# A change to a kernel

A Trainium2 kernel in raw Bass. Each change is traced through the code before it is run; then its result is given, and at the end why.

## The inputs

From the reference program:

~~~python
kernel_name = 'mk_prb_d2_jaxref_r8_78e25d'
~~~

The reference program's inputs, by name, type and shape:

~~~text
L0_attn_x: float32 [8, 256, 256]
L0_attn_Wq: float32 [256, 256]
L0_attn_Wk: float32 [256, 256]
L0_attn_Wv: float32 [256, 256]
L0_attn_Wo: float32 [256, 256]
L0_ffn_gate_w: float32 [8, 256]
L0_ffn_shared_wg: float32 [352, 256]
L0_ffn_shared_wu: float32 [352, 256]
L0_ffn_shared_wd: float32 [256, 352]
L0_ffn_exp_wg: float32 [8, 176, 256]
L0_ffn_exp_wu: float32 [8, 176, 256]
L0_ffn_exp_wd: float32 [8, 256, 176]
L1_attn_W_d_q: float32 [85, 256]
L1_attn_b_d_q: float32 [85]
L1_attn_q_norm_g: float32 [85]
L1_attn_q_norm_b: float32 [85]
L1_attn_W_u_q: float32 [256, 85]
L1_attn_b_u_q: float32 [256]
L1_attn_W_d_kv: float32 [136, 256]
L1_attn_b_d_kv: float32 [136]
L1_attn_kv_norm_g: float32 [128]
L1_attn_kv_norm_b: float32 [128]
L1_attn_W_u_kv: float32 [384, 128]
L1_attn_b_u_kv: float32 [384]
L1_attn_W_o: float32 [256, 256]
L1_attn_b_o: float32 [256]
L1_ffn_gate_W_packed: int32 [2048, 128]
L1_ffn_gate_scales: float32 [2048, 8]
L1_ffn_up_W_packed: int32 [2048, 128]
L1_ffn_up_scales: float32 [2048, 8]
L1_ffn_down_W_packed: int32 [256, 1024]
L1_ffn_down_scales: float32 [256, 64]
~~~

## The kernel

This version passes the check below. Parts that the changes do not touch are left out, as marked.

~~~python
from contextlib import ExitStack
import concourse.bass as bass
from concourse import mybir
F32 = mybir.dt.float32
F32R = mybir.dt.float32r
BF16 = mybir.dt.bfloat16
F16 = mybir.dt.float16
I32 = mybir.dt.int32
U16 = mybir.dt.uint16
U32 = mybir.dt.uint32
ALU = mybir.AluOpType
ACT = mybir.ActivationFunctionType
AX = mybir.AxisListType
P = 128
D = 256
# ... lines 16 to 18 left out
NT = 512
G = TOKENS // NT
EPS = 1e-5
E_FF, N_EXP, SH_FF = 176, 8, 352
T0 = 3
ST_M = [128, 128, SH_FF - 256]
SU_W = SH_FF + N_EXP
HALVES, HG = 2, 2
TT = HG * NT // P
TILES = 23
PAIRS = (TILES + 1) // 2
# ... lines 30 to 49 left out
O_QKV = 3 * KD * D
# ... lines 51 to 60 left out
R_COLS = R_START + 24
ROUTE_STEPS = 31
ROUND = float(2 ** 23 + P - 1)
# ... lines 64 to 68 left out
A_O = A_UKV + 2 * D
WA_COLS = A_O + KD * D
# ... lines 71 to 76 stand in the diff
W4_AT = dict(zip((8, 10, 12, 14, 16, 18, 20, 22, 24, 26, 30, 32, 34, 36, 38, 40, 42, 44), range(6, 2 * NQ)))
W4_ORDER = (6, 7, 8, 0, 1, 9, 10, 11, 4, 5, 2, 3)
# ... lines 79 to 81 left out
def transformer_blocks(nc, xT, xtok, w0, wa, turn_w, biasc, biasv, cols, spread_c, bo, ones_c, ident_c, identb_c,
                       mask_c, ones_rows, route_c, qs4, x1s, w4s, xs0, xs1, ys0, ys1, out):
    ctx = ExitStack()
    with ctx:
        def sb(name, shape, dt, where=ctx):
            return where.enter_context(nc.sbuf_tensor(name, shape, dt))
        def sem(name):
            return ctx.enter_context(nc.semaphore(name))
        wh = sb("wh", [P, W0_COLS], F32R)
# ... lines 91 to 98 left out
        ones = sb("ones", [P, P], F32)
        epsb = sb("epsb", [P, 1], F32)
        identf = sb("identf", [P, P], F32)
        slot = sb("slot", [P, HALVES, 2, TT], I32)
        share = sb("share", [P, HALVES, 2, TT], F32)
        w_at = sb("w_at", [1, HALVES, 24], I32)
# ... lines 105 to 110 left out
        cy = ExitStack()
        yl = sb("yl", [P, KD, SEQ], F32R, cy)
# ... lines 113 to 119 stand in the diff
        xl = sb("xl", [P, KD, NT], F32R)
        act = sb("act", [P, 2, NT], F32)
# ... lines 122 to 129 left out
        c0 = ExitStack()
        cl = ExitStack()
        late = sb("late", [P, 2 * O_QKV], F32, cl)
        cl.close()
        wqh = sb("wqh", [P, O_QKV], F32R, c0)
        wql = sb("wql", [P, O_QKV], F32R, c0)
        unit = sb("unit", [P, 1], F32, c0)
        rc = sb("rc", [P, R_COLS], F32, c0)
        bx = sb("bx", [P, 4, 6], F32, c0)
        mvx = sb("mvx", [P, G, 4, 2], F32, c0)
        sdx = sb("sdx", [P, G + 1, 4], F32, c0)
        rsx = sb("rsx", [P, G, 4], F32, c0)
# ... lines 142 to 148 stand in the diff
        cv = ExitStack()
        hth = sb("hth", [P, 2, D], F32R, cv)
        htl = sb("htl", [P, 2, D], F32R, cv)
        cv.close()
        vs = sb("vs", [P, 2, NT], F32, c0)
# ... lines 154 to 156 left out
        ws = sb("ws", [P, 2, 2, QW], I32, c0)
# ... lines 158 to 208 left out
        pv = ctx.enter_context(nc.psum_tensor("pv", [P, NT], F32))
# ... lines 210 to 216 left out
        s_whi = sem("weights_hi")
# ... lines 218 to 226 left out
            sem, ("v_scaled", "kv", "kv_summed", "vhat", "vhat_hi", "vhat_split"))
        s_oproj = sem("vhat_used")
# ... lines 229 to 235 stand in the diff
                  "expert_down", "expert_rows"))
        s_yd = [sem(f"expert_rows_out{i}") for i in range(2)]
# ... lines 238 to 240 left out
        s_gu, s_act, s_h, s_hh, s_hl, s_dn = map(
# ... lines 242 to 252 left out
        s_qkv, s_vb, s_turnw, s_spread = map(sem, ("qkv", "v_biased", "rotary_in_weights", "spread_ready"))
# ... lines 254 to 281 left out
            return token_rows(g)[:, i, :]
        def logit_part(u):
# ... lines 284 to 294 stand in the diff
            return 2 * ((t + 1) % 2)
        def back_rows(c):
# ... lines 297 to 303 left out
        def turned_in(q):
# ... lines 305 to 307 left out
            if q == TILES - 2:
                return PAIRS
# ... lines 310 to 312 left out
        def pair_of(q):
            return PAIRS * (q // TILES) + q % TILES // 2
        def pair_tiles(pp):
# ... lines 316 to 322 stand in the diff
            if pp == HALVES * PAIRS - 1:
                return xn[:, 2:2 + pair_tiles(pp), :]
            b = 2 * (pp % 2)
            return rows_out[:, b:b + pair_tiles(pp), :]
        def pair_rows(dram, pp):
            a = 2 * (pp % PAIRS)
            return dram[a * P:(a + pair_tiles(pp)) * P, :].rearrange("(t p) d -> p t d", p=P)
# ... lines 330 to 374 left out
        def _(sp):
# ... lines 376 to 409 left out
            def rows_load(pp):
                h = pp // PAIRS
# ... lines 412 to 422 stand in the diff
            def clear(h):
                rows = xs_d[h].rearrange("(t p) d -> p t d", p=P)
                sp.dma_start(rows, yg[:, 0, :].unsqueeze(1).to_broadcast([P, TILES, D])).then_inc(s_fill[h], 16)
# ... lines 426 to 433 left out
            sp.dma_start(identf[:, :], ident_c).then_inc(s_ident, 16)
# ... lines 435 to 470 left out
            rows_load(0)
            rows_load(1)
# ... lines 473 to 481 stand in the diff
                    w4_out(4 + q // 7)
# ... lines 483 to 498 left out
            sp.wait_ge(s_ey, HALVES * TILES)
            for done in s_yd:
                sp.wait_ge(done, 16 * PAIRS)
# ... lines 502 to 538 left out
        def _(pe):
# ... lines 540 to 560 left out
            def back(c):
                pe.wait_ge(s_cw, c + 1)
                if c == 0:
                    pe.wait_ge(s_rt, ROUTE_STEPS * HALVES)
# ... lines 565 to 577 left out
            def turn_tokens(g):
# ... lines 579 to 583 left out
                for k in range(KD):
                    for i in range(4):
                        mm = pe.transpose(acc[:, k, i * P:(i + 1) * P], tokens(g, i)[:, k * P:(k + 1) * P], identf[:, :])
                    mm.then_inc(s_xt, 1)
# ... lines 588 to 594 stand in the diff
                                      identf[ST_M[2]:ST_M[2] + N_EXP, ST_M[2]:ST_M[2] + N_EXP])
                mm.then_inc(s_lg, 1)
            def counts(h):
                pe.wait_ge(s_rt, ROUTE_STEPS * h + 12)
# ... lines 599 to 606 stand in the diff
                if g and m == 0 and j != 1:
                    pe.wait_ge(s_h, T0 * g - (j == 0))
                if m == 1 and j == 1:
                    pe.wait_ge(s_vs, 2 * g + 1)
                if m == 1 and j == 2:
                    pe.wait_ge(s_kv, 2 * g + 1)
                xi, xo = x_parts(g)
                for k in range(KD):
                    if m == 0 and j == 0:
                        pe.wait_ge(s_xl0, KD * g + k + 1)
                    s = w0k(which * KD * D, D, k, m * P, (m + 1) * P)
                    mm = prod(ring[bank[m]][:, :], (wqh[:, s], wql[:, s]), xi[:, k, :], xo[:, k, :], k == 0, k == KD - 1)
                mm.then_inc(done, 1)
            def shared(g, t):
# ... lines 621 to 638 left out
                mm.then_inc(s_gu, 1)
# ... lines 640 to 651 left out
            def attn_out(g):
                pe.wait_ge(s_vhl, 2 * g + 2)
                pe.wait_ge(s_xl0, KD * min(g + 2, G))
                for m in range(KD):
                    for k in range(KD):
                        s = w0k(O_O, D, k, m * P, (m + 1) * P)
# ... lines 658 to 664 stand in the diff
                    pe.wait_ge(s_h, T0 * G)
# ... lines 666 to 672 stand in the diff
                                     max_val=(N_EXP - 1) * E_COLS)
            def expert_in(q, at):
# ... lines 675 to 687 left out
            def turn_gated(q):
# ... lines 689 to 693 left out
                for c in range(2):
                    mm = pe.transpose(turned_bank(q)[:, c * P:(c + 1) * P],
                                      gates[:, 2 + q % 2, c * E_CH:(c + 1) * E_CH], identf[:, :])
                mm.then_inc(s_eth, 1)
            def expert_out(q, at):
# ... lines 699 to 705 stand in the diff
                for c in range(2):
                    tok = slice(c * P, (c + 1) * P)
                    gi, go = hth[0:E_CH, q % 2, tok], htl[0:E_CH, q % 2, tok]
                    cols = bass.ds(at + (O_E + 4 * E_FF + c * D), D)
                    pe.matmul(o, gi, wh[0:E_CH, cols], start=c == 0, stop=False, skip_group_check=True)
                    pe.matmul(o, gi, wl[0:E_CH, cols], start=False, stop=False, skip_group_check=True)
                    mm = pe.matmul(o, go, wh[0:E_CH, cols], start=False, stop=c == 1, skip_group_check=True)
# ... lines 713 to 732 left out
            for g in range(G):
# ... lines 734 to 748 left out
                shared(g, 2)
                attn_out(g)
# ... lines 751 to 762 stand in the diff
                shared_down(g, 2)
            at = [None] * HALVES * TILES
            pe.wait_ge(s_rt, ROUTE_STEPS)
            at[0] = expert_at(0)
            for q in range(HALVES * TILES):
                expert_in(q, at[q])
                if q == HALVES * TILES - 1:
# ... lines 770 to 773 left out
                if q + 1 < HALVES * TILES:
                    if q + 1 == TILES:
                        pe.wait_ge(s_rt, ROUTE_STEPS * HALVES)
# ... lines 777 to 809 left out
            def up_k(nb):
# ... lines 811 to 813 left out
                for m in range(KD):
                    s = slice(A_UKV + m * P, A_UKV + (m + 1) * P)
                    o = ring[2][:, m * SEQ:(m + 1) * SEQ]
                    for part in (cth, ctl):
                        pe.matmul(o, spread[0:D_QR, :], part[0:D_QR, 0, :], start=part is cth, stop=False,
                                  skip_group_check=True)
# ... lines 820 to 831 left out
            def scores(nb, *fills):
                for j in fills:
# ... lines 834 to 847 left out
                    for n, h in enumerate(heads):
                        o = ring[j % 2][:, n * width:(n + 1) * width]
                        pe.matmul(o, qT[0:SLOT, h, i * P:(i + 1) * P], kT[0:SLOT, h, 0:width], start=True, stop=False,
                                  skip_group_check=True)
                        mm = pe.matmul(o[:, i * P:(i + 1) * P], ident[:, :], maskq[:, :], start=False, stop=True,
                                       skip_group_check=True)
# ... lines 854 to 861 left out
            def probs(nb, *fills):
                for f in fills:
                    if f == 0:
                        pe.wait_ge(s_ones, 16)
                        pe.wait_ge(s_md, 32 * (nb + 1))
                        pe.wait_ge(s_mx, 12 * nb + 12)
                    if f >= 2:
                        pe.wait_ge(s_e, 12 * nb + f - 1)
                    hg, part = f // 3, f % 3
                    kt = 0 if part < 2 else 1
                    heads = range(4 * hg + 2 * part, 4 * hg + 2 * part + 2) if kt == 0 else \
                        range(4 * hg, 4 * hg + 4)
                    width = SEQ - kt * P
                    for n, h in enumerate(heads):
                        o = ring[f % 2][:, n * width:(n + 1) * width]
                        pe.matmul(o, kT[0:SLOT + 2, h, kt * P:(kt + 1) * P], qT[0:SLOT + 2, h, kt * P:SEQ], start=True,
                                  stop=False, skip_group_check=True)
                        mm = pe.matmul(o[:, 0:P], ident[:, :], maskk[:, :], start=False, stop=True,
                                       skip_group_check=True)
                    mm.then_inc(s_sT, 1)
            def values(nb, hg):
# ... lines 883 to 893 left out
                for i in range(2):
                    for hn in range(4):
                        o = bank[:, (4 * i + hn) * 51:(4 * i + hn + 1) * 51]
                        for kt in range(i + 1):
# ... lines 898 to 902 left out
                            pe.matmul(o, ph[:, slot, col:col + P], vv, start=kt == 0, stop=False,
                                      skip_group_check=True)
                            mm = pe.matmul(o, pl[:, slot, col:col + P], vv, start=False, stop=kt == i,
                                           skip_group_check=True)
# ... lines 907 to 930 left out
            for g in range(G):
                b0, b1 = 2 * g, 2 * g + 1
                def gate1(t):
                    n = T0 * G + g * T1 + t
                    if g == 0 and t == 0:
                        pe.wait_ge(s_w4, 2 * (step_of(5) + 1))
                    elif g == 0 and t % 4 == 0:
                        pe.wait_ge(s_w4in[t // 4 - 1], 32)
                    if g == 0 and t == 4:
                        pe.wait_ge(s_w4, 4 * NQ)
                    if g == 0 and t == 0:
                        pe.wait_ge(s_yo, HALVES * PAIRS - 1)
                    if t == 9:
                        pe.wait_ge(s_vb, b1 + 1)
                    elif t == 15 and g < G - 1:
                        pe.wait_ge(s_std, g + 2)
                    elif not second_gate(t):
                        pe.wait_ge(s_act, n - second_gate(t - 1))
                    half1(g, t, 0).then_inc(s_gate, 1)
                def up1(t):
                    n = T0 * G + g * T1 + t
                    pe.wait_ge(s_h, n)
                    if g == 0 and t == 0:
                        pe.wait_ge(s_yo, HALVES * PAIRS)
                    half1(g, t, 1).then_inc(s_gu, 1)
                def down1(t):
                    if t == 0:
                        pe.wait_ge(s_res, G + g)
                    down(T0 * G + g * T1 + t, down_at(t), P, t == T1 - 1, t == 0)
                gate1(0)
                up1(0)
                turn_latents(b0)
                gate1(1)
# ... lines 964 to 973 stand in the diff
                latents(b1)
                down1(2)
# ... lines 976 to 979 left out
                gate1(4)
                scores(b0, 2, 3)
                up1(4)
# ... lines 983 to 989 left out
                gate1(5)
                scores(b0, 8, 9)
                up1(5)
                scores(b0, 10, 11)
# ... lines 994 to 1005 stand in the diff
                up1(7)
                probs(b0, 2, 3)
                down1(6)
                probs(b0, 4, 5)
                gate1(8)
                probs(b0, 6, 7)
                values(b0, 0)
# ... lines 1013 to 1020 stand in the diff
                up1(9)
                scores(b1, 0, 1)
                down1(8)
                scores(b1, 2, 3)
                turn_y(b0)
                gate1(10)
                scores(b1, 4, 5)
                up1(10)
# ... lines 1029 to 1045 left out
                probs(b1, 0, 1)
                up1(13)
                probs(b1, 2, 3)
                down1(12)
                probs(b1, 4, 5)
                gate1(14)
                probs(b1, 6, 7)
                values(b1, 0)
# ... lines 1054 to 1061 stand in the diff
                up1(15)
                down1(14)
# ... lines 1064 to 1068 left out
                down1(15)
                project(b1)
        @block.scalar
        def _(a):
# ... lines 1073 to 1075 left out
            def ln_std(n):
                a.wait_ge(s_var, n - G + 1)
# ... lines 1078 to 1083 stand in the diff
                for n in which:
                    a.wait_ge(s_stage[n % NS], 16 * (n // NS + 1))
                    if n == TURNED:
                        a.wait_ge(s_turnw, 3)
                    a.activation(pieces[n][1], staged(n), ACT.Copy).then_inc(s_whi, 1)
# ... lines 1089 to 1093 left out
            def activate(n, bank, rows, func):
                a.wait_ge(s_gu, n + 1)
# ... lines 1096 to 1108 left out
            def tokens_hi(g):
                for k in range(KD):
                    a.wait_ge(s_xt, KD * g + k + 1)
                    if g >= 2 and k == 0:
                        a.wait_ge(s_gu, T0 * (g - 1))
                    a.activation(x_parts(g)[0][:, k, :], acc[:, k, :], ACT.Copy).then_inc(s_xh0, 1)
            def logit_rows(g):
# ... lines 1116 to 1118 left out
                else:
                    a.wait_ge(s_gu, T0 * (g + 1))
# ... lines 1121 to 1123 left out
            def scores_of(h):
                a.wait_ge(s_lg, h + 1)
                if h:
                    a.wait_ge(s_rt, ROUTE_STEPS * h)
                a.activation(rt[:, 0, :], logit_bank(h)[:, 0:N_EXP * TT], ACT.Sigmoid).then_inc(s_sig, 1)
# ... lines 1129 to 1136 left out
            def rows_hi(pp):
                a.wait_ge(s_tx, pp + 1)
# ... lines 1139 to 1153 left out
            def weigh_first(c):
# ... lines 1155 to 1157 left out
                if c == 0:
                    a.wait_ge(s_rt, ROUTE_STEPS * HALVES)
                a.activation(first, first, ACT.Copy, scale=share[:, h, 0, i:i + 1]).then_inc(s_cw0, 1)
            def expert_rows(pp):
                n = pair_tiles(pp)
                a.wait_ge(s_ey, TILES * (pp // PAIRS) + 2 * (pp % PAIRS) + n)
# ... lines 1164 to 1173 left out
            weights(2)
            for g in range(G):
# ... lines 1176 to 1179 left out
                if g == 0:
                    weights(3, 4)
# ... lines 1182 to 1187 stand in the diff
                if g >= 2:
                    scales_hi((g - 2) * 2)
                for t in range(T0):
# ... lines 1191 to 1194 left out
                        logit_rows(g)
                    activate(n, ring[gate_bank(t)], ST_M[t], ACT.Silu)
# ... lines 1197 to 1210 stand in the diff
                if turned_in(q) is not None:
                    rows_hi(turned_in(q))
# ... lines 1213 to 1216 left out
                if q == 16:
                    a.wait_ge(s_disp[1], 16 * 2 * TT)
# ... lines 1219 to 1299 left out
            for g in range(G):
                b0, b1 = 2 * g, 2 * g + 1
                tile = lambda t: T0 * G + g * T1 + t
                gelu = lambda t: activate1(tile(t))
# ... lines 1304 to 1312 left out
                gelu(0)
                hi(0)
                affine_latents(b0)
                gelu(1)
# ... lines 1317 to 1325 stand in the diff
                gelu(3)
# ... lines 1327 to 1330 left out
                gelu(4)
# ... lines 1332 to 1385 left out
        def _(pool):
# ... lines 1387 to 1392 left out
            def weights(*which):
                for n in which:
                    pool.wait_ge(s_whi, n + 1)
                    low(pieces[n][2], staged(n), pieces[n][1]).then_inc(s_wlo[1], 1)
            def w4_parts(k):
# ... lines 1398 to 1401 left out
                if in_place(k):
                    pool.wait_ge(s_dn, T0 * G)
                    if at + QW > O_E + E_COLS:
                        pool.wait_ge(s_ey, TILES + 2 * N_EXP)
                    elif at + QW > O_E:
                        pool.wait_ge(s_ey, TILES + N_EXP)
# ... lines 1408 to 1413 left out
                pool.tensor_tensor(hi, w, scl_h[:, n % 2, :], ALU.mult).then_inc(s_w4, 1)
                pool.tensor_tensor(lo, w, scl(n), ALU.mult).then_inc(s_w4, 1)
            def rows_out_to(h, *tiles):
                pool.wait_ge(s_rt, ROUTE_STEPS * h + 28)
# ... lines 1418 to 1422 left out
            def rows_back(c):
                h, i = c // TT, c % TT
                if c in (0, 7):
                    for done in s_yd:
                        pool.wait_ge(done, 16 * PAIRS // 2 * (1 if c == 0 else HALVES))
# ... lines 1428 to 1432 left out
                elif c == 3:
                    pool.wait_ge(s_disp[1], 16 * 2 * TT)
# ... lines 1435 to 1491 left out
            def split_values(nb):
# ... lines 1493 to 1503 left out
                pool.tensor_tensor(part(2), vf, part(1), ALU.subtract).then_inc(s_vsp, 1)
            for g in range(G):
                n0 = T0 * G + g * T1
                b0, b1 = 2 * g, 2 * g + 1
                def probs_lo(nb, *fills):
                    for f in fills:
# ... lines 1510 to 1514 left out
                        pool.tensor_tensor(pl[:, n % NP, :], exps(n), ph[:, n % NP, :],
                                           ALU.subtract).then_inc(s_plp, 1)
# ... lines 1517 to 1544 left out
        def _(v):
            def sub(dst, src, hi):
                return v.tensor_tensor(dst, src, hi.bitcast(F32), ALU.subtract)
            def ln_centre(n):
                v.wait_ge(s_cadd, 4 * (n - G + 1))
                v.wait_ge(s_mean, n - G + 1)
                if n == G:
                    v.wait_ge(s_gu, T0 * G)
                mean = ln_bank(n).unsqueeze(1).to_broadcast([P, KD, NT])
                v.tensor_tensor(xc[:, :, :], xg(n), mean, ALU.subtract).then_inc(s_xc, 1)
# ... lines 1555 to 1559 left out
            def ln_scale(n):
                v.wait_ge(s_rstd, 4 * (n - G + 1))
                v.tensor_tensor(xc[:, :, :], xc[:, :, :], std_of(n)[:, :].unsqueeze(1).to_broadcast([P, KD, NT]),
                                ALU.mult).then_inc(s_xn, 1)
            def ln_lo(n):
                v.wait_ge(s_xh, n - G + 1)
                sub(xl[:, :, :], xc[:, :, :], xh[:, :, :]).then_inc(s_xl, 1)
            def weights(*which):
                for n in which:
                    v.wait_ge(s_whi, n + 1)
                    sub(pieces[n][2], staged(n), pieces[n][1]).then_inc(s_wlo[0], 1)
# ... lines 1571 to 1579 left out
            def token_norm(g):
# ... lines 1581 to 1583 left out
                for i in range(4):
                    v.tensor_scalar(tokens(g, i), tokens(g, i), mvx[:, g, i, 0:1], rsx[:, g, i:i + 1],
                                    ALU.subtract, ALU.mult).then_inc(s_xnn, 1)
# ... lines 1587 to 1592 left out
            ei = lambda ap: ap.rearrange("p (e i) -> p e i", i=TT)
            over_e = lambda ap: ap.unsqueeze(2).to_broadcast([P, TT, N_EXP])
            over_i = lambda ap: ap.unsqueeze(2).to_broadcast([P, N_EXP, TT])
            def choose(h, a):
# ... lines 1597 to 1603 left out
                else:
                    v.wait_ge(s_rt, n - 1)
                    v.scalar_tensor_tensor(out=ie(score), in0=first, scalar=-2.0, in1=ie(rt[:, 0, :]), op0=ALU.mult,
                                           op1=ALU.add).then_inc(s_rt, 1)
# ... lines 1608 to 1610 left out
                v.tensor_tensor(ie(rt[:, 1, :]), ie(score), over_e(best[:, a, :]), ALU.is_ge).then_inc(s_rt, 1)
                v.wait_ge(s_rt, n + 2)
                v.tensor_tensor(ie(rt[:, 2, :]), ie(rt[:, 1, :]), desc, ALU.mult).then_inc(s_rt, 1)
                v.wait_ge(s_rt, n + 3)
                v.tensor_reduce(total[:, a, :], ie(rt[:, 2, :]), AX.X, ALU.max).then_inc(s_rt, 1)
                v.wait_ge(s_rt, n + 4)
                v.tensor_tensor(ei(pick[:, a, :]).rearrange("p e i -> p i e"), ie(rt[:, 2, :]), over_e(total[:, a, :]),
                                ALU.is_equal).then_inc(s_rt, 1)
# ... lines 1619 to 1625 stand in the diff
                v.reciprocal(total[:, 1, :], total[:, 0, :]).then_inc(s_rt, 1)
                v.wait_ge(s_rt, r + 14)
                v.scalar_tensor_tensor(out=share[:, h, :, :], in0=best[:, :, :], scalar=ROUTE_SCALE,
                                       in1=total[:, 1:2, :].to_broadcast([P, 2, TT]), op0=ALU.mult,
# ... lines 1630 to 1636 stand in the diff
                v.wait_ge(s_rt, r + 16)
                v.tensor_tensor_scan(incl, rc[:, R_MASK:R_MASK + n], tot, 0.0, ALU.mult, ALU.add).then_inc(s_rt, 1)
                v.wait_ge(s_rt, r + 17)
                v.tensor_scalar(size, ei(incl)[:, :, TT - 1], ROUND, None, ALU.add).then_inc(s_rt, 1)
                v.wait_ge(s_rt, r + 18)
# ... lines 1642 to 1663 stand in the diff
                                ALU.add).then_inc(s_rt, 1)
                v.wait_ge(s_rt, r + 27)
# ... lines 1666 to 1672 stand in the diff
                v.tensor_reduce(rt[0:1, 3, 0:24], past, AX.X, ALU.add).then_inc(s_rt, 1)
                v.wait_ge(s_rt, r + 30)
                v.tensor_scalar(w_at[0:1, h, :], rt[0:1, 3, 0:24], float(N_EXP - 1), float(E_COLS), ALU.min,
                                ALU.mult).then_inc(s_rt, 1)
            def attention(g, m):
# ... lines 1678 to 1682 left out
                v.tensor_tensor(vfl[:, m, :], ring[(1, 0)[m]][:, :], vs[:, m, :], ALU.mult).then_inc(s_kv, 1)
                v.wait_ge(s_kv, n + 1)
                for b in range(NT // SEQ):
                    cols = slice(b * SEQ, (b + 1) * SEQ)
                    v.tensor_tensor_scan(kvt[:, m, cols], unit[:, :].to_broadcast([P, SEQ]), vfl[:, m, cols], 0.0,
                                         ALU.mult, ALU.add).then_inc(s_scan, 1)
                v.wait_ge(s_scan, 2 * n + 2)
                v.wait_ge(s_q, n + 1)
                v.tensor_tensor(vfl[:, m, :], ring[(2, 1)[m]][:, :], kvt[:, m, :], ALU.mult).then_inc(s_vh, 1)
# ... lines 1692 to 1695 left out
            def residual(g):
                v.wait_ge(s_dn, T0 * (g + 1))
                v.wait_ge(s_x[g % 2], 16 * (g // 2 + 1))
                v.tensor_tensor(xg(g), xg(g), acc[:, :, :], ALU.add).then_inc(s_res, 1)
# ... lines 1700 to 1703 left out
            def expert_gated(q):
# ... lines 1705 to 1707 left out
                v.tensor_tensor(gates[:, 2 + q % 2, 0:E_FF], gates[:, q % 2, 0:E_FF], ring[q % 2][:, E_FF:2 * E_FF],
                                ALU.mult).then_inc(s_eh, 1)
# ... lines 1710 to 1713 left out
            def weigh_rows(c):
# ... lines 1715 to 1717 left out
                v.scalar_tensor_tensor(out=rows[:, 1, :], in0=rows[:, 1, :], scalar=share[:, h, 1, i:i + 1],
                                       in1=rows[:, 0, :], op0=ALU.mult, op1=ALU.add).then_inc(s_cw, 1)
            def add_rows(c):
# ... lines 1721 to 1724 left out
                v.tensor_tensor(to, to, back_bank(c).rearrange("p (k t) -> p k t", k=KD),
                                ALU.add).then_inc(s_cadd, 1)
            def turn_weights():
# ... lines 1728 to 1731 left out
                v.tensor_tensor(own, own, part(1), ALU.mult).then_inc(s_turnw, 1)
                v.tensor_tensor(part(0), part(0), part(2), ALU.mult).then_inc(s_turnw, 1)
                v.wait_ge(s_turnw, 2)
                v.tensor_tensor(own, own, part(0), ALU.add).then_inc(s_turnw, 1)
# ... lines 1736 to 1743 left out
            def code_join(k):
                j, n = k % 2, k // 2
                if j == 0:
                    v.wait_ge(s_sclh, n + 1)
                    v.scalar_tensor_tensor(out=scl(n), in0=scl(n), scalar=F4_UNIT,
                                           in1=scl_h[:, n % 2, :], op0=ALU.mult, op1=ALU.subtract).then_inc(s_scll, 1)
# ... lines 1750 to 1752 left out
            def gated(n, bank, rows):
# ... lines 1754 to 1758 left out
                v.tensor_tensor(hf[0:rows, n % 2, :], act[0:rows, n % 2, :], bank[0:rows, :],
                                ALU.mult).then_inc(s_h, 1)
            v.memset(epsb[:, :], EPS).then_inc(s_prep, 1)
            v.memset(unit[:, :], 1.0).then_inc(s_prep, 1)
# ... lines 1763 to 1773 left out
            for g in range(G):
# ... lines 1775 to 1784 left out
                for t in range(T0):
# ... lines 1786 to 1789 left out
                    if g == 0 and t == 1:
                        weights(6)
                    if g == 0 and t == 2:
                        token_norm(2)
                        token_norm(3)
                    if g == 1 and t == 0:
# ... lines 1796 to 1804 stand in the diff
                    if g == 2 and t == 0:
                        owners(0)
# ... lines 1807 to 1825 left out
            def bias_latents(nb):
# ... lines 1827 to 1830 left out
                v.tensor_tensor(c[:, :, :], ring[2][:, :].rearrange("p (t n) -> p t n", t=2)[:, :, 0:C_W], both(bc[:, :]),
                                ALU.add).then_inc(s_c, 1)
# ... lines 1833 to 1879 left out
            def gated1(n):
                v.wait_ge(s_act, n + 1)
                v.wait_ge(s_gu, n + 1)
                v.tensor_tensor(hf[:, n % 2, :], hf[:, n % 2, :], pv[:, :], ALU.mult).then_inc(s_h, 1)
            def norm_latents(nb):
# ... lines 1885 to 1888 left out
                for t in range(2):
                    for w in range(2):
                        i = 2 * t + w
                        v.tensor_scalar(cn[:, t, seg[w]], c[:, t, seg[w]], mv[:, i, 0:1], crs[:, i:i + 1],
                                        ALU.subtract, ALU.mult).then_inc(s_cn, 1)
# ... lines 1894 to 1899 left out
            def turn_bias():
                v.wait_ge(s_const, 16 * 9)
                v.tensor_tensor(bqc[:, :, :], gb[:, C_BQ:C_BQ + 4].rearrange("p (i m) -> p i m", i=2),
                                gb[:, C_COS:C_COS + 4].rearrange("p (i m) -> p i m", i=2), ALU.mult).then_inc(s_turnw, 1)
                v.wait_ge(s_turnw, 4)
                v.tensor_tensor(bqc[:, 0, :], bqc[:, 0, :], bqc[:, 1, :], ALU.add).then_inc(s_turnw, 1)
            def q_rest(nb):
                v.wait_ge(s_q0, 2 * nb + 2)
                for m in range(KD):
                    v.scalar_tensor_tensor(out=qf[:, m, :], in0=ring[2][:, m * SEQ:(m + 1) * SEQ],
                                           scalar=bqc[:, 0, m:m + 1], in1=qp[:, 0, m, :], op0=ALU.add,
                                           op1=ALU.subtract).then_inc(s_qr, 1)
            def q_third(nb):
                v.wait_ge(s_q1, nb + 1)
                v.tensor_tensor(qp[:, 2, :, :], qf, qp[:, 1, :, :], ALU.subtract).then_inc(s_q2, 1)
            def k_rest(nb):
                v.wait_ge(s_k0, 2 * nb + 2)
                for m in range(KD):
                    v.scalar_tensor_tensor(out=kf[:, m, :], in0=ring[2][:, m * SEQ:(m + 1) * SEQ],
                                           scalar=gb[:, C_BK + m:C_BK + m + 1], in1=kp[:, 0, m, :], op0=ALU.add,
                                           op1=ALU.subtract).then_inc(s_kr, 1)
            def k_third(nb):
                v.wait_ge(s_k1, nb + 1)
                v.tensor_tensor(kp[:, 2, :, :], kf, kp[:, 1, :, :], ALU.subtract).then_inc(s_k2, 1)
            def bias_v(nb):
# ... lines 1925 to 1927 left out
                v.tensor_tensor(vf.rearrange("p t h d -> p t (h d)"), tiles(ring[2]), both(bv[:, :]),
                                ALU.add).then_inc(s_vb, 1)
# ... lines 1930 to 1938 left out
            def split_max(nb):
                v.wait_ge(s_mx, 12 * (nb + 1))
                v.tensor_scalar(nm[:, :, 0, :], mx[:, :, :], -1.0, None, ALU.mult).then_inc(s_nm, 1)
                v.wait_ge(s_nm, 2 * nb + 1)
                v.scalar_tensor_tensor(out=nm[:, :, 1, :], in0=mx[:, :, :], scalar=-1.0, in1=nm[:, :, 0, :],
                                       op0=ALU.mult, op1=ALU.subtract).then_inc(s_nm, 1)
            def normalize(nb, hg):
# ... lines 1946 to 1950 left out
                v.tensor_reduce(ys[:, :, :], bank, AX.X, ALU.add).then_inc(s_yst, 1)
# ... lines 1952 to 1954 left out
                v.tensor_tensor(y[:, :, 4 * hg:4 * hg + 4, :],
                                ys[:, :, 0:DH].rearrange("p (i h) d -> p i h d", i=2),
                                yr[:, :].rearrange("p (i h) -> p i h", i=2).unsqueeze(3).to_broadcast([P, 2, 4, DH]),
                                ALU.mult).then_inc(s_yn, 1)
# ... lines 1959 to 1964 left out
            def probs_lo(nb, hg):
                n = 12 * nb + 3 * hg + 2
                v.wait_ge(s_pha, 2 * (n // 3) + 2)
                v.tensor_tensor(pl[:, n % NP, :], exps(n), ph[:, n % NP, :], ALU.subtract).then_inc(s_pld, 1)
# ... lines 1969 to 1973 left out
            for g in range(G):
                b0, b1 = 2 * g, 2 * g + 1
                tile1 = lambda t: gated1(T0 * G + g * T1 + t)
# ... lines 1977 to 1979 left out
                tile1(0)
# ... lines 1981 to 1983 left out
                tile1(1)
                q_rest(b0)
# ... lines 1986 to 1993 stand in the diff
                tile1(3)
# ... lines 1995 to 2190 left out
~~~

## The check

Each version is built for the chip and then run in the instruction-level simulator with its race detector on. The run must end, and the outputs must be finite and agree with the reference within bounds. A version can fail by a data race, a semaphore race, a deadlock, NaN or inf, wrong values, a read of memory that it has not written, or a refusal by the build. The simulator fills memory that was never written with NaN and refuses most reads of bytes that still belong to an earlier tile.

## Change 1, to the kernel above

~~~diff
--- before.py
+++ after.py
@@ -71,6 +71,7 @@
 NS = 4
 STAGE = E_COLS
 EARLY, TURN_W = 13, 15
+FLIGHT = 4
 QW = 512
 NQ = 3 * MLP // QW
 F4_UNIT = 2.0 ** 14
@@ -113,7 +114,7 @@
         cy.close()
         sq = sb("sq", [P, KD, NT], F32)
         cr = ExitStack()
-        rt = sb("rt", [P, 8, N_EXP * TT], F32, cr)
+        rs = sb("rs", [P, 3, N_EXP * TT], F32, cr)
         cr.close()
         std = sb("std", [P, NT], F32)
         xh = sb("xh", [P, KD, NT], F32R)
@@ -142,7 +143,7 @@
         pick = sb("pick", [P, 2, N_EXP * TT], F32, c0)
         best = sb("best", [P, 2, TT], F32, c0)
         total = sb("total", [P, 2, TT], F32, c0)
-        filled = sb("filled", [P, 3, N_EXP], F32, c0)
+        sizes = sb("sizes", [P, N_EXP], F32, c0)
         place_f = sb("place_f", [P, 2, TT], F32, c0)
         xn = sb("xn", [P, 4, D], F32, c0)
         lgt1 = sb("lgt1", [P, NT], F32, c0)
@@ -229,7 +230,7 @@
         s_up, s_lgt, s_lg, s_sig, s_rt, s_pfx = map(
             sem, ("up_ahead", "logit_rows", "logits", "scores", "route_steps", "counts"))
         s_disp = [sem(f"rows_out{i}") for i in range(2)]
-        s_xs = [sem(f"rows_in{i}") for i in range(2)]
+        s_xs = [sem(f"rows_in{i}") for i in range(FLIGHT)]
         s_tx, s_xth, s_xtl = map(sem, ("rows_turned", "rows_hi", "rows_split"))
         s_egu, s_sil, s_eh, s_eth, s_hth, s_htl, s_ey, s_yo = map(
             sem, ("expert_gate_up", "expert_activated", "expert_gated", "expert_turned", "expert_hi", "expert_split",
@@ -284,11 +285,14 @@
             rows = slice(ST_M[2], ST_M[2] + N_EXP)
             return (lgt0, lgt1)[u][rows, :]
         def logit_bank(h):
-            return pv[:, 0:N_EXP * TT]
+            return rt[:, 0, :]
         def count_bank(h):
-            return pv[:, P:2 * P]
+            return pv[:, 2 * P:3 * P]
         def up_bank(g, t):
             return pm if t == T0 - 1 and g % HG == 1 else ring[gate_bank(t) + 1]
+        tables = pv[:, :].rearrange("p (a n) -> p a n", n=N_EXP * TT)
+        rt = tables[:, 0:4, :]
+        filled = pv[:, 3 * P:3 * P + 3 * N_EXP].rearrange("p (a e) -> p a e", e=N_EXP)
         def x_parts(g):
             return (xh, xl) if g % 2 == 0 else (xh1, xl1)
         def gate_bank(t):
@@ -316,7 +320,10 @@
             first = 2 * (pp % PAIRS)
             return min(2, TILES - first)
         xs_d, ys_d = (xs0, xs1), (ys0, ys1)
-        rows_in = late[:, 4 * D:8 * D].rearrange("p (b d) -> p b d", d=D)
+        rows_late = late[:, 4 * D:8 * D].rearrange("p (b d) -> p b d", d=D)
+        rows_xh = xh[:, :, :].rearrange("p k t -> p (k t)").bitcast(F32).rearrange("p (b d) -> p b d", d=D)
+        def rows_in(pp):
+            return (rows_xh, rows_late)[pp % FLIGHT // 2][:, 2 * (pp % 2):2 * (pp % 2) + pair_tiles(pp), :]
         rows_out = act[:, :, :].rearrange("p a (b d) -> p (a b) d", d=D)
         gates = hf[:, :, :].rearrange("p a (b d) -> p (a b) d", d=D)
         def rows_from(pp):
@@ -412,11 +419,12 @@
                 if pp % PAIRS == 0:
                     sp.wait_ge(s_disp[h], 16 * 2 * TT)
                 if pp == 0:
+                    sp.wait_ge(s_gu, T0 * (G - 1))
+                if pp == 2:
                     sp.wait_ge(s_q, 2 * G)
-                if pp >= 2:
-                    sp.wait_ge(s_tx, pp - 1)
-                b = 2 * (pp % 2)
-                sp.dma_start(rows_in[:, b:b + pair_tiles(pp), :], pair_rows(xs_d[h], pp)).then_inc(s_xs[pp % 2], 16)
+                if pp >= FLIGHT:
+                    sp.wait_ge(s_tx, pp - FLIGHT + 1)
+                sp.dma_start(rows_in(pp), pair_rows(xs_d[h], pp)).then_inc(s_xs[pp % FLIGHT], 16)
             def rows_store(pp):
                 sp.wait_ge(s_yo, pp + 1)
                 sp.dma_start(pair_rows(ys_d[pp // PAIRS], pp), rows_from(pp)).then_inc(s_yd[pp % 2], 16)
@@ -473,9 +481,11 @@
             for q in range(HALVES * TILES):
                 if q == 0:
                     rows_load(2)
+                    rows_load(3)
+                    rows_load(4)
                 turned = turned_in(q)
-                if turned is not None and turned + 2 < HALVES * PAIRS:
-                    rows_load(turned + 2)
+                if turned is not None and turned + FLIGHT < HALVES * PAIRS:
+                    rows_load(turned + FLIGHT)
                 if q >= 3 and pair_done(q - 3) is not None:
                     rows_store(pair_done(q - 3))
                 if q in (0, 7):
@@ -588,7 +598,7 @@
             def turn_logits(h):
                 pe.wait_ge(s_lgt, HG * (h + 1))
                 if h:
-                    pe.wait_ge(s_rt, 25)
+                    pe.wait_ge(s_rt, ROUTE_STEPS)
                 for i in range(TT):
                     mm = pe.transpose(logit_bank(h)[:, i * N_EXP:(i + 1) * N_EXP],
                                       logit_part(i // 4)[:, i % 4 * P:(i % 4 + 1) * P],
@@ -599,8 +609,8 @@
                 if h == 0:
                     pe.wait_ge(s_const, 32)
                 n = N_EXP * TT
-                pe.matmul(count_bank(h)[:, 0:n], rc[:, 0:P], rt[:, 4, :], start=True, stop=True, skip_group_check=True)
-                pe.matmul(count_bank(h)[:, n:2 * n], ones[:, :], rt[:, 4, :], start=True, stop=True,
+                pe.matmul(count_bank(h)[:, 0:n], rc[:, 0:P], rs[:, 0, :], start=True, stop=True, skip_group_check=True)
+                pe.matmul(count_bank(h)[:, n:2 * n], ones[:, :], rs[:, 0, :], start=True, stop=True,
                           skip_group_check=True).then_inc(s_pfx, 1)
             def qkv(g, m, j):
                 which, bank, done = ((2, (0, 3), s_v), (1, (1, 0), s_k), (0, (2, 1), s_q))[j]
@@ -658,7 +668,7 @@
                         mm = prod(acc[:, m, :], (wh[:, s], wl[:, s]), vhh[:, k, :], vhl[:, k, :], k == 0, False)
                 mm.then_inc(s_oproj, 1)
             def turn_rows(pp):
-                pe.wait_ge(s_xs[pp % 2], 16 * (pp // 2 + 1))
+                pe.wait_ge(s_xs[pp % FLIGHT], 16 * (pp // FLIGHT + 1))
                 if pp:
                     pe.wait_ge(s_xtl, pp)
                 else:
@@ -666,7 +676,7 @@
                 for t in range(pair_tiles(pp)):
                     for k in range(KD):
                         mm = pe.transpose(ring[2][:, t * D + k * P:t * D + (k + 1) * P],
-                                          rows_in[:, 2 * (pp % 2) + t, k * P:(k + 1) * P], identf[:, :])
+                                          rows_in(pp)[:, t, k * P:(k + 1) * P], identf[:, :])
                 mm.then_inc(s_tx, 1)
             def expert_at(q):
                 return pe.value_load(w_at[0:1, q // TILES, q % TILES:q % TILES + 1], min_val=LOWEST[q % TILES] * E_COLS,
@@ -699,7 +709,7 @@
                 pp, t = pair_of(q), q % TILES % 2
                 pe.wait_ge(s_htl, q + 1)
                 if pp == 1 and t == 0:
-                    pe.wait_ge(s_rt, ROUTE_STEPS + 25)
+                    pe.wait_ge(s_rt, ROUTE_STEPS * HALVES)
                 if pp >= 2 and t == 0:
                     pe.wait_ge(s_yo, pp - 1)
                 o = (pm, pv)[pp % 2][:, t * D:(t + 1) * D]
@@ -751,12 +761,12 @@
                 if g == 0:
                     pe.wait_ge(s_wlo[0], 3)
                 shared_down(g, 0)
+                if g < G - 1:
+                    qkv(g + 1, 0, 0)
                 if g % HG == 1:
                     counts(g // HG)
                 shared_down(g, 1)
-                if g < G - 1:
-                    qkv(g + 1, 0, 0)
-                else:
+                if g == G - 1:
                     for i in range(2):
                         pe.wait_ge(s_wlo[i], len([n for n in lo_of[i] if n < EARLY]))
                     turn_rows(0)
@@ -964,10 +974,10 @@
                 up1(1)
                 up_q(b0)
                 down1(0)
+                gate1(2)
                 up_k(b0)
-                gate1(2)
+                up1(2)
                 up_v(b0)
-                up1(2)
                 down1(1)
                 gate1(3)
                 up1(3)
@@ -994,12 +1004,12 @@
                 down1(4)
                 if g < G - 1:
                     pe.wait_ge(s_cadd, 4 * g + 8)
+                gate1(6)
                 turn_max(b0)
-                gate1(6)
                 up_q(b1)
                 up1(6)
+                down1(5)
                 up_k(b1)
-                down1(5)
                 gate1(7)
                 probs(b0, 0, 1)
                 up_v(b1)
@@ -1013,8 +1023,8 @@
                 up1(8)
                 probs(b0, 8, 9)
                 values(b0, 1)
+                probs(b0, 10, 11)
                 down1(7)
-                probs(b0, 10, 11)
                 values(b0, 2)
                 gate1(9)
                 values(b0, 3)
@@ -1054,8 +1064,8 @@
                 up1(14)
                 probs(b1, 8, 9)
                 values(b1, 1)
+                probs(b1, 10, 11)
                 down1(13)
-                probs(b1, 10, 11)
                 values(b1, 2)
                 gate1(15)
                 values(b1, 3)
@@ -1078,6 +1088,8 @@
                 a.activation(std_of(n)[:, :], ln_bank(n), ACT.Sqrt, bias=epsb[:, :]).then_inc(s_std, 1)
             def ln_hi(n):
                 a.wait_ge(s_xn, n - G + 1)
+                if n == G:
+                    a.wait_ge(s_tx, HALVES * PAIRS - 2)
                 a.wait_ge(s_gu, T0 * G + T1 * (n - G))
                 a.activation(xh[:, :, :], xc[:, :, :], ACT.Copy).then_inc(s_xh, 1)
             def weights(*which):
@@ -1182,6 +1194,8 @@
                 if g % HG:
                     logit_rows(g)
                 vhat_hi(g, 0)
+                if g == 1:
+                    weights(9)
                 if g % HG:
                     scores_of(g // HG)
                 vhat_hi(g, 1)
@@ -1197,14 +1211,14 @@
                     if t:
                         split_h(n - 1, ST_M[t - 1])
                     if g < 2:
-                        weights(*(((5,), (6,), (7,)), ((8,), (9,), (10,)))[g][t])
+                        weights(*(((5,), (6,), (7,)), ((8,), (10,), (11,)))[g][t])
                     if t == T0 - 1:
                         split_h(n, ST_M[t])
                 if g == 0:
                     token_std(2)
                     token_std(3)
                 if g == 1:
-                    weights(11, 12)
+                    weights(12)
             rows_hi(0)
             for q in range(HALVES * TILES):
                 expert_act(q)
@@ -1317,9 +1331,9 @@
                 hi(1)
                 q_first(b0)
                 q_second(b0)
+                gelu(2)
                 k_first(b0)
                 k_second(b0)
-                gelu(2)
                 hi(2)
                 if g < G - 1:
                     weigh_first(4 * g + 4)
@@ -1619,7 +1633,7 @@
             def shares(h):
                 r = ROUTE_STEPS * h
                 v.wait_ge(s_rt, r + 11)
-                v.tensor_tensor(rt[:, 4, :], pick[:, 0, :], pick[:, 1, :], ALU.add).then_inc(s_rt, 1)
+                v.tensor_tensor(rs[:, 0, :], pick[:, 0, :], pick[:, 1, :], ALU.add).then_inc(s_rt, 1)
                 v.scalar_tensor_tensor(out=total[:, 0, :], in0=best[:, 1, :], scalar=1e-20, in1=best[:, 0, :],
                                        op0=ALU.add, op1=ALU.add).then_inc(s_rt, 1)
                 v.wait_ge(s_rt, r + 13)
@@ -1630,7 +1644,7 @@
                                        op1=ALU.mult).then_inc(s_rt, 1)
             def offsets(h):
                 r, n = ROUTE_STEPS * h, N_EXP * TT
-                tot, incl = rt[:, 5, :], rt[:, 6, :]
+                tot, incl = rs[:, 1, :], rt[:, 0, :]
                 size, base, end = filled[:, 0, :], filled[:, 1, :], filled[:, 2, :]
                 v.wait_ge(s_pfx, h + 1)
                 v.tensor_scalar(tot, count_bank(h)[:, n:2 * n], float(D), None, ALU.mult).then_inc(s_rt, 1)
@@ -1642,22 +1656,22 @@
                 v.tensor_scalar(size.bitcast(U32), size.bitcast(U32), 0xFFFFFFFF - (P - 1), None,
                                 ALU.bitwise_and).then_inc(s_rt, 1)
                 v.wait_ge(s_rt, r + 19)
-                v.tensor_scalar(base, size, float(2 ** 23), None, ALU.subtract).then_inc(s_rt, 1)
+                v.tensor_scalar(sizes[:, :], size, float(2 ** 23), None, ALU.subtract).then_inc(s_rt, 1)
                 v.wait_ge(s_rt, r + 20)
-                v.tensor_tensor_scan(end, unit[:, :].to_broadcast([P, N_EXP]), base, 0.0, ALU.mult,
+                v.tensor_tensor_scan(end, unit[:, :].to_broadcast([P, N_EXP]), sizes[:, :], 0.0, ALU.mult,
                                      ALU.add).then_inc(s_rt, 1)
                 v.wait_ge(s_rt, r + 21)
-                v.tensor_tensor(base, end, base, ALU.subtract).then_inc(s_rt, 1)
+                v.tensor_tensor(base, end, sizes[:, :], ALU.subtract).then_inc(s_rt, 1)
             def positions(h):
                 r, n = ROUTE_STEPS * h, N_EXP * TT
-                tot, incl, dest, base = rt[:, 5, :], rt[:, 6, :], rt[:, 7, :], filled[:, 1, :]
+                tot, incl, dest, base = rs[:, 1, :], rt[:, 0, :], rs[:, 2, :], filled[:, 1, :]
                 v.tensor_tensor(dest, incl, tot, ALU.subtract).then_inc(s_rt, 1)
                 v.wait_ge(s_rt, r + 23)
                 v.tensor_tensor(dest, dest, count_bank(h)[:, 0:n], ALU.add).then_inc(s_rt, 1)
                 v.wait_ge(s_rt, r + 24)
-                v.tensor_tensor(ei(dest), ei(dest), over_i(base), ALU.add).then_inc(s_rt, 1)
+                v.tensor_tensor(ei(rt[:, 3, :]), ei(dest), over_i(base), ALU.add).then_inc(s_rt, 1)
                 v.wait_ge(s_rt, r + 25)
-                v.tensor_tensor(rt[:, 1:3, :], pick[:, :, :], rt[:, 7:8, :].to_broadcast([P, 2, n]),
+                v.tensor_tensor(rt[:, 1:3, :], pick[:, :, :], rt[:, 3:4, :].to_broadcast([P, 2, n]),
                                 ALU.mult).then_inc(s_rt, 1)
                 v.wait_ge(s_rt, r + 26)
                 v.tensor_reduce(place_f[:, :, :], rt[:, 1:3, :].rearrange("p a (e i) -> p a i e", i=TT), AX.X,
@@ -1666,7 +1680,7 @@
                 v.tensor_copy(slot[:, h, :, :], place_f[:, :, :]).then_inc(s_rt, 1)
             def owners(h):
                 r = ROUTE_STEPS * h
-                past = rt[0:1, 4:7, :].rearrange("p a b -> p (a b)").rearrange("p (j e) -> p j e", e=N_EXP)
+                past = rs[0:1, 0:3, :].rearrange("p a b -> p (a b)").rearrange("p (j e) -> p j e", e=N_EXP)
                 v.tensor_tensor(past, rc[0:1, R_START:R_START + 24].unsqueeze(2).to_broadcast([1, 24, N_EXP]),
                                 filled[0:1, 2:3, :].to_broadcast([1, 24, N_EXP]), ALU.is_ge).then_inc(s_rt, 1)
                 v.wait_ge(s_rt, r + 29)
@@ -1796,9 +1810,9 @@
                         weights(8)
                     if g == 1 and t == 1:
                         choose(0, 1)
+                    if g == 1 and t == 2:
                         shares(0)
                         weights(10)
-                    if g == 1 and t == 2:
                         offsets(0)
                         positions(0)
                         residual(1)
@@ -1986,8 +2000,8 @@
                 q_third(b0)
                 k_rest(b0)
                 k_third(b0)
+                tile1(2)
                 bias_v(b0)
-                tile1(2)
                 back0 = 4 * g + 4
                 if g < G - 1:
                     weigh_rows(back0)
~~~

### Trace

1. Hunks in order.
- `FLIGHT = 4` is new.
- `rt` [P,8,64] in SBUF becomes `rs` [P,3,64]. `filled` becomes `sizes` [P,8].
- `s_xs` grows from 2 to 4 semaphores.
- `rt` and `filled` become views of PSUM bank `pv`; `logit_bank` is now `rt[:, 0, :]` and `count_bank` moves to `pv[:, 2 * P:3 * P]`.
- `rows_in` becomes a function over `xh` and `late`.
- SP: the waits of `rows_load` and the preloads change.
- PE: the `turn_logits` wait, the `counts` operand, the `turn_rows` wait and source, the `expert_out` wait, and the place of `qkv(g+1,0,0)` against `counts`. In the second phase `gate1`, `up_k`, `down1` and `probs` are reordered.
- ACT: `ln_hi` gains a wait on `s_tx`. `weights(9)` moves ahead of the t loop, whose pieces become 8, 10, 11, then 12. `gelu(2)` moves.
- DVE: routing steps use `rs`, `rt`, `sizes` and `filled`. `shares(0)` and `weights(10)` move to t == 2. `tile1(2)` moves.

2. Layout of `pv`. TT = 2*512/128 = 8, so one table is 64 fp32. `rt` is columns 0:256, `count_bank` 256:384 and `filled` 384:408. All fit in 512 and nothing overlaps. `rs` takes 768 bytes where `rt` took 2048. `sizes` takes 32 where `filled` took 96. No space is added.

3. Does any printed Vector step now take two PSUM tensor inputs? The Trainium skill's PSUM page says the second would read as zeros.
- `size` reads `incl`, then itself. The scan to `end` reads `unit` and `sizes`, both SBUF.
- `base` reads `end` (PSUM) and `sizes` (SBUF).
- `dest` reads `incl` and `tot` (SBUF), then `dest` (SBUF) and `count_bank`.
- `rt[:, 3]` reads `dest` (SBUF) and `base`. The product reads `pick` (SBUF) and `rt[:, 3:4]`.
- `past` reads `rc` and `filled`.

Each has one PSUM input, and all outputs are 4-byte. The operands `first` and `score` in `choose` are set on omitted lines.

4. Can PE write `pv` while DVE uses it? `counts(h)` waits for `s_rt` 31h+12, which is the write of `rs[:, 0]`. DVE steps 13 to 15 touch `total`, `best` and `share` in SBUF. Step 16 waits `v.wait_ge(s_pfx, h + 1)`. `turn_logits(1)` waits for 31, the last step of `owners(0)`. `expert_out` at pp == 1 waits for 62. These close the bank overlap. Where DVE runs `owners(1)` relative to the expert loop is on omitted lines, so that wait cannot be tested for a cycle.

5. Row tiles.
- Pairs 0 and 1 lie in `xh`. `s_gu` >= T0*(G-1) = 9 covers the last use of `xh` in the first phase (g = 2, t = 2).
- Pairs 2 and 3 lie in `late` floats 1024:2048, over `wqh`/`wql`, and pair 2 waits for `s_q` 8.
- Pair 4 waits for `s_tx` 1, pair 12 for 9 and pair 23 for 20. Each is the turn of pair pp-4.
- `s_xs[pp % 4]` is waited at 16*(pp//4+1): 16 for pair 0, 64 for pair 12, 96 for pair 23.
- Preloads are 0 to 4, and turned 1 then brings 5.
- The last pairs in `xh` are 20 and 21, and `ln_hi` waits for `s_tx` 22.

All agree.

6. Does `qkv(g+1,0,0)` before `counts` and `shared_down(g,1)` make a cycle? It waits for `s_h` 3(g+1)-1, at g = 1 that is 5, the second tile of g = 1. `gate_bank(1)` is 0, so `ring[0]` is then free. `s_xl0` was already awaited in `attn_out(g)`. DVE's `shares(0)` gives step 12 and does not depend on `shared_down(1,1)`. `residual(1)` needs `s_dn` 6, but follows `offsets(0)`, which needs only `s_pfx`. No cycle appears.

7. Does the weight splitting keep its count? ACT writes the high part of a piece by `a.activation(pieces[n][1], staged(n), ACT.Copy).then_inc(s_whi, 1)`. The reader on DVE is `v.wait_ge(s_whi, n + 1)` and then `sub(pieces[n][2], staged(n), pieces[n][1])`. Count n+1 means "piece n is written" only if ACT handles the pieces in the order 0, 1, 2 and so on.

Before the change ACT's order was 5, 6, 7 in g = 0, then 8, 9, 10 in g = 1, then 11, 12. After it, g = 1 has `vhat_hi(g, 0)` and then `if g == 1: weights(9)`. Only then comes the t loop with `((8,), (10,), (11,))`. The order is 7, 9, 8, 10, 11, 12.

Values of `s_whi`: after piece 7 it is 8; after piece 9 it is 9; after piece 8 it is 10; after piece 10 it is 11.

8. Who waits for piece 8? DVE, at g == 1 and t == 0, runs `weights(8)`, which waits for `s_whi` >= 9. That value is now reached by the increment of piece 9, while `pieces[8][1]` has not been written. Pieces 10, 11 and 12 are back in step. A waiter for piece 9 needs 10, which is later than necessary and safe.

9. Does something else on DVE order it behind ACT's copy of piece 8? DVE's visible wait on ACT in this loop is `s_act` through `gated`, though its exact call line is left out. At t = 0 that would be satisfied by `activate(3)`. In ACT's loop `activate(n, ...)` stands before the `weights(*...)[g][t]` line, so even this wait ends before piece 8 is copied. `s_stage` orders only the staging DMA against ACT. The next `s_act` increment belongs to t = 1, which DVE reaches after `weights(8)`. No printed line orders ACT's write of `pieces[8][1]` before DVE's read, and the engines share no queue. The suspicion stands: a read on DVE and a write on ACT of the same `wh` bytes, unordered.

If DVE runs first it reads bytes that piece 8 has not yet filled, but the unordered pair exists on any schedule. The increments of `s_whi` all come from ACT in queue order, so the wait is met by one definite increment, the wrong one. That is a data race rather than a semaphore race.

10. Remaining moves.
- In the second phase, `up_k` behind `gate1(2)` and `gelu(2)` ahead of `k_first` move together on PE and ACT, as do `tile1(2)` and `bias_v` on DVE.
- `probs(.., 10, 11)` before `down1` keeps its own waits.
- `shares(0)` and `weights(10)` at t == 2 wait for `s_whi` 11, which is piece 10 after the change.

11. Weighing. The PSUM routing tables and the four-deep row loads hold on the printed lines. The certain fault is the order 9 before 8 on ACT against the count in `v.wait_ge(s_whi, n + 1)`. It is met in g = 1, before routing ends and before the expert loop. The forecast is a data race on the high part of weight piece 8. An unwritten read or wrong low weights would be the same fault seen another way.

Verdict before the run: it fails with a data race (chance of passing: 5 in 100).

### Result

The version failed with a data race.

~~~text
RaceCondition: Single-core race (core 0)
READ(wh) without proper synchronization with prior op WRITE(wh) which is Activation instruction #39, but this READ is only synchronized with Activation instructions through #38.
Prior Instruction I-8248 : ACT Activation wait:S[weights_in0]>=48 out=[dt.float32r@wh_set+6352:[[12432, 128], [1, 1216]]] in=[dt.float32@stage_set:[[4864, 128], [1, 1216]], 0, 1, 0] func=ActivationFunctionType.Copy  update:S[weights_hi]++1
Current Instruction I-10887 : DVE TensorTensor wait:S[weights_hi]>=9 out=[dt.float32r@wl_set+6352:[[12432, 128], [1, 1216]]] in=[dt.float32@stage_set:[[4864, 128], [1, 1216]], dt.float32@wh_set+6352:[[12432, 128], [1, 1216]]] op=AluOpType.subtract  update:S[weights_split0]++1
~~~

## Trying a fix

Steps 7 to 9 found it: ACT's I-8248, #38's successor #39, writes piece 8 at `wh_set+6352`, while DVE's I-10887 waits `weights_hi` >= 9, already supplied by piece 9. The early place should carry piece 8, and t = 0 piece 9, restoring numerical order.

~~~diff
--- before.py
+++ after.py
@@ -1196,5 +1196,5 @@
                 vhat_hi(g, 0)
                 if g == 1:
-                    weights(9)
+                    weights(8)
                 if g % HG:
                     scores_of(g // HG)
@@ -1212,5 +1212,5 @@
                         split_h(n - 1, ST_M[t - 1])
                     if g < 2:
-                        weights(*(((5,), (6,), (7,)), ((8,), (10,), (11,)))[g][t])
+                        weights(*(((5,), (6,), (7,)), ((9,), (10,), (11,)))[g][t])
                     if t == T0 - 1:
                         split_h(n, ST_M[t])
~~~

ACT then copies 7, 8, 9, 10, 11, 12, so count 9 includes piece 8 and count 10 piece 9. The early copy stays, with the same number of increments and no space added. Piece 8's stage slot was last used by piece 4, copied in g = 0, so a cycle is unlikely. The larger risk is a second fault on left-out lines, such as the place of `owners(1)` against `expert_out`. Chance of passing: 90 in 100.

The patched version passed the check.

The run confirms the cure in the simulator, with the race detector on; the patched version was not run on a chip. Piece 8 takes the early place and piece 9 moves to t = 0, where piece 8 stood before the change. Piece 9 gives up the place ahead of the t loop, but it still comes one tile earlier than its t = 1 before the change, and no wait is added. The two hunks were run only together. The pass also met the forecast's remaining worry, `owners(1)` against `expert_out`.

## Why change 1 failed

The deciding rule comes from the code's own counting: `v.wait_ge(s_whi, n + 1)` names piece n only while ACT copies the pieces in ascending order. Before the change, ACT's order 5 to 12 alone protected these lines. A chip would be exposed too: the Trainium skill's overview says engines run in parallel, synchronize only through semaphores, and that unsynced access to the same memory is a real hazard. DVE could subtract stale `wh` bytes and store a wrong low part.

The trace in hindsight. The forecast was right, and by the real cause. Steps 7, 8 and 9 decided it, and they hold.

Step 4 left the place of `owners(1)` open, and step 9 the line that calls `gated`; both lines are left out. The wait for `s_act` that step 9 calls visible is also on left-out lines of `gated`; on DVE only `gated1` prints one.

Two sentences are wrong in detail, and neither changes the forecast. Step 3 says that each listed instruction has one PSUM input, but the scan to `end` has none, as its own list shows. Step 10 says that `shares(0)` waits for `s_whi` 11, but it waits for `s_rt` 11, and only `weights(10)` waits for `s_whi` 11. Steps 2 to 6 and 10 judged the PSUM tables, the four-deep row loads and the reordering sound on printed lines. The patched version keeps all of these and passed, so the result settles those doubts for the simulator; for the chip they are not run.

To carry over. When a change moves one item of a series whose completion is counted on a single semaphore, write out the producer's new order and check that each `wait_ge(s, n + 1)` still implies that item n is done.
